# A change to a kernel

A Trainium2 kernel in raw Bass. Each change is traced through the code before it is run; then its result is given, and at the end why.

## The inputs

From the reference program:

~~~python
kernel_name = 'mk_metaformer_d2_conv_nchw128_r2_aad092'
~~~

The reference program's inputs, by name, type and shape:

~~~text
x: float32 [8, 64, 64, 64]
L0_conv_kernel_base: complex64 [513, 64, 64]
L0_ffn_router_w: float32 [64, 8]
L0_ffn_router_b: float32 [8]
L0_ffn_expert_w: float32 [8, 64, 64]
L0_ffn_expert_b: float32 [8, 64]
L1_conv_kernels: float32 [64, 1, 29, 29]
L1_ffn_router_w: float32 [64, 8]
L1_ffn_router_b: float32 [8]
L1_ffn_expert_w: float32 [8, 64, 64]
L1_ffn_expert_b: float32 [8, 64]
~~~

## The kernel

This version passes the check below. Parts that the changes do not touch are left out, as marked.

~~~python
from contextlib import ExitStack
import numpy as np
import concourse.bass as bass
from concourse import mybir
F32 = mybir.dt.float32
F16 = mybir.dt.float16
I32 = mybir.dt.int32
ALU = mybir.AluOpType
ACT = mybir.ActivationFunctionType
AX = mybir.AxisListType
B, C, H, W = 8, 64, 64, 64
P = 128
MODES = 32
NF = MODES // 2 + 1
NJ = 2 * NF
HI, WI = 8, 16
HB, WB = H // HI, W // WI
NT = HB * WB * B
BO, BP, B2 = 2, 2, 2
BH, BQ = 2, 4
KS = 29
NE = 8
KRING = 3
PITCH = 38
BY, BX = 6, 3
NBLOCK = BY * BX
TAPS = 2412
WINDOW = 1834
CENTRE = 31 * PITCH + 23
TAP_SCALE = 256.0
# ... lines 31 to 51 left out
        high = m.astype(np.float16)
# ... lines 53 to 55 left out
def metaformer(nc, x_chan, x_rows, x_tok, spec_pairs, spec_last, dft, dft16, inv_h, inv_c, ident, ident16,
               experts0, experts1, rank, taps, out):
    ctx = ExitStack()
    with ctx:
        def sb(name, cols, dt=F32):
            return ctx.enter_context(nc.sbuf_tensor(name, [P, cols], dt))
        def sem(name):
            return ctx.enter_context(nc.semaphore(name))
        pair = [ctx.enter_context(nc.psum_tensor(f"pair{i}", [P, 1024], F32)) for i in range(4)]
        bank = [pair[i // 2][:, 512 * (i % 2):512 * (i % 2) + 512] for i in range(8)]
        R1 = sb("R1", NT * C)
        X = sb("X", NT * C)
        R3 = sb("R3", 2 * 64 * P + 8 * P)
        XV = X[:, :].rearrange("p (t c) -> p t c", c=C)
# ... lines 70 to 95 left out
        ident_sb = sb("ident_sb", P)
        ident16_sb = sb("ident16_sb", P, F16)
        work = sb("work", 1480)
        stat = work[:, 0:384].rearrange("p (g k) -> p g k", k=6)
        piece_stat = [work[:, at:at + 384].rearrange("p (g k) -> p g k", k=6) for at in (0, 960)]
        small = [work[:, 384 + 64 * i:448 + 64 * i] for i in range(9)]
        tok_tmp = [work[:, 384 + 64 * i + 32:448 + 64 * i] for i in range(9)]
        wa = work[:, 960:1220].bitcast(F16)
# ... lines 104 to 110 stand in the diff
        prods = [r[:, at:at + 4 * 448].rearrange("p (t k) -> p t k", t=4)
                 for r, at in ((R3, 12288), (R3, 14336), (R1, 10240), (R3, 8192))]
        ident_scaled = inv_h_sb[:, 0:2 * P].bitcast(F32)
        quarter = [R1[:, 512 * i:512 * (i + 1)] for i in (24, 25, 26, 27, 0, 1, 2, 3)]
# ... lines 115 to 119 left out
        eps, minus_half_eps, three_halves, minus_half, eps_c, minus_half_eps_c, minus_half_c, scale_c = (
            rank_sb[:, NE + i:NE + i + 1] for i in range(8))
        taps_f32 = R1[:, 5120:5120 + TAPS]
        taps_16 = R1[:, 7680:7680 + TAPS // 2].bitcast(F16)
        taps_dram = nc.dram_tensor("taps_halves", [2, C, P, WINDOW], F16, kind="Internal")
        bands = [R3[:, WINDOW * i:WINDOW * (i + 1)].bitcast(F16).rearrange("p (s n) -> p s n", s=2)
# ... lines 126 to 138 stand in the diff
        dft_in = sem("dft_in")
# ... lines 140 to 178 left out
        stored = sem("stored")
        raw_in = sem("raw_in")
        weights_step = sem("weights_step")
        ones_ready = sem("ones_ready")
        ident_ready = sem("ident_ready")
        stats_ready = sem("stats_ready")
# ... lines 185 to 191 stand in the diff
        logits_ready = sem("logits_ready")
# ... lines 193 to 195 left out
        y_used = sem("y_used")
        half_ready = sem("half_ready")
        quarter_ready = sem("quarter_ready")
        sum_copied = sem("sum_copied")
        taps_in = sem("taps_in")
# ... lines 201 to 206 stand in the diff
        plane_low = sem("plane_low")
        bands_in = [sem(f"bands_in{i}") for i in range(4)]
        blocks_ready = sem("blocks_ready")
        low_blocks_ready = sem("low_blocks_ready")
        convolved = sem("convolved")
        conv_copied = sem("conv_copied")
        summed = sem("summed")
        CT = 32
        NCHUNK = NT // CT
        NPAIR = CT // 2
        EC = NE * C
# ... lines 218 to 233 stand in the diff
        PARTS_AT = (0, 1, 1, 3, 3, 4, 5, 7)
        SQUARE_AT, EXP_AT, ROOT_AT = 11, 12, 14
# ... lines 236 to 242 left out
        PIECE_STEPS = 10
        UNITS = ((0, 0, 32), (0, 32, 64), (1, 0, 32), (1, 32, 64), (2, 0, 64), (3, 0, 64))
        UNIT_AT = {0: 0, 4: 1, 8: 2, 12: 3, 16: 4, 24: 5}
# ... lines 246 to 251 stand in the diff
        NSTEP, PER_STEP = 8, 17
# ... lines 253 to 294 left out
        def _(sp):
# ... lines 296 to 343 left out
            sp.dma_start(raws_at[0], experts0).then_inc(raw_in, 16)
            sp.wait_ge(inv2, 32)
            for r in BLOCKS:
                sp.dma_start(taps_f32[r], taps).then_inc(taps_in, 16)
# ... lines 348 to 363 stand in the diff
                for i in range(4):
                    sp.wait_ge(blocks_ready, 4 * m + i + 1)
# ... lines 366 to 376 stand in the diff
            else:
                eng.wait_ge(inv2_read_v, g + 1 - sum(o < g for o in POOLED))
        @block.gpsimd
        def _(pool):
# ... lines 381 to 490 left out
            def add_again(layer, k, g):
# ... lines 492 to 494 left out
                if not (isinstance(k, int) and k == 0 and layer == 0):
# ... lines 496 to 501 stand in the diff
                    add_again(layer, k, g)
                    if ahead and g == CENTRE_AT:
                        centre_tokens(layer, k + 3, 1 - q)
                    if ahead and g == VAR_AT:
# ... lines 506 to 544 stand in the diff
                    token_newton(layer, k, k % 2)
# ... lines 546 to 548 left out
                for m in range(2):
                    expert_chunk(layer, 2 * m + 1, 1, True)
                    expert_chunk(layer, 2 * m + 2, 0, True)
                for k in range(5, NCHUNK):
# ... lines 553 to 560 stand in the diff
        @block.vector
        def _(dve):
            def root_step(i, sem, base, mean, rstd, tmp, stats, eps):
                s, dd, q, hv, t = tmp
                dve.wait_ge(sem, base + i)
                if i == 0:
                    dve.tensor_tensor(s, stats[:, :, 1], stats[:, :, 4], ALU.add)
# ... lines 568 to 574 stand in the diff
                    ins = dve.scalar_tensor_tensor(out=t, in0=dd, scalar=0.25, in1=q, op0=ALU.mult, op1=ALU.add)
# ... lines 576 to 611 left out
            def stats_part(layer, k, q, i):
                n = layer * NCHUNK + k
                if i == 0 and not (layer == 0 and isinstance(k, int) and k < 2):
                    dve.wait_ge(tok_step, (n - 2) * TOK_STEPS + 1)
                for t in range(4 * i, 4 * i + 4):
                    last = dve.bn_stats(stat[:, 32 * q + t, :], X[:, bass.ds(k * CT * C + t * C, C)])
                if i == 7:
                    last.then_inc(stats_ready, 1)
# ... lines 620 to 723 left out
            def low_parts(layer, k, j):
# ... lines 725 to 731 stand in the diff
                n = layer * NCHUNK + k
# ... lines 733 to 773 left out
            def weigh_pair(layer, k, q, p):
# ... lines 775 to 780 left out
                dve.tensor_tensor(pr.rearrange("p t (e c) -> p t e c", c=C),
                                  pair[p % 2][:, :].rearrange("p (t e c) -> p t e c", t=2, c=C)[:, :, 0:NE - 1, :],
                                  g.unsqueeze(3).to_broadcast([P, 2, NE - 1, C]), ALU.mult).then_inc(y_used, 1)
            def expert_chunk(layer, k, q, following, normed, ahead):
# ... lines 785 to 825 stand in the diff
                dve.tensor_tensor(low[:, at, :], plane[q].rearrange("p (c t) -> p c t", c=4), high[:, at, :],
                                  ALU.subtract).then_inc(plane_low, 1)
            def unpack(c, i, j):
                dve.wait_ge(bands_in[i], 16 * ((c - i) // 4 + 1) if isinstance(c, int) else 16 * c[1] + 16)
                n = c if isinstance(c, int) else c[0]
                if not isinstance(c, int) or c >= 2:
                    dve.wait_ge(convolved, n - 1)
                dve.tensor_copy(block_words(j, 0), band_words(i, 0)).then_inc(blocks_ready, 1)
            def add_channel(c, i):
                dve.wait_ge(convolved, c + 1)
# ... lines 836 to 850 stand in the diff
                plane_low_part(1, 1)
                with dve.Fori(1, GROUPS // 2) as m:
                    for h in range(2):
                        for i in range(4):
                            unpack((8 * m - 4 + 4 * h + i, 2 * m - 1 + h), i, i % 2)
                            add_channel(8 * m - 6 + 4 * h + i, (i + 2) % 4)
                            if i == 1:
                                plane_low_part(2 * m + h, h)
# ... lines 859 to 869 stand in the diff
                    dve.wait_ge(inv2, g + 1)
# ... lines 871 to 892 left out
            for layer in range(2):
                if layer:
                    for k in range(2):
# ... lines 896 to 913 stand in the diff
                    expert_chunk(layer, 2 * m + 2, 0, True, True, True)
# ... lines 915 to 920 left out
        def _(act):
# ... lines 922 to 1012 left out
            def square_gap(layer, k):
                base = (layer * NCHUNK + k) * TOK_STEPS
                act.wait_ge(tok_step, base + 1)
                act.activation(tok_tmp[3], tok_tmp[1], ACT.Square, scale=4.0).then_inc(tok_step, 1)
            def root_seed(layer, k):
                base = (layer * NCHUNK + k) * TOK_STEPS
                act.wait_ge(tok_step, base + 3)
                act.activation(tok_tmp[4], tok_tmp[3], ACT.Identity, bias=minus_half_eps, scale=-0.5 / C)
                act.activation(tok_tmp[5], tok_tmp[3], ACT.Ln, bias=eps, scale=1.0 / C).then_inc(tok_step, 1)
                act.wait_ge(tok_step, base + 4)
# ... lines 1023 to 1059 stand in the diff
            def exp_second(layer, k):
                n = layer * NCHUNK + k
                act.wait_ge(gate_step, n * GATE_STEPS + 7)
                act.activation(gs[6], gs[1], ACT.Exp, scale=1.0 / SCALE).then_inc(exped, 1)
                act.wait_ge(exped, 2 * n + 1)
                act.activation(gs[3], gs[6], ACT.Identity, bias=rank_sb[:, NE - 1:NE], scale=1.0).then_inc(exped, 1)
# ... lines 1066 to 1074 stand in the diff
                            if wanted and p == NORM_AT[j]:
# ... lines 1076 to 1084 left out
                    if following and p == EXP_AT:
# ... lines 1086 to 1091 stand in the diff
                if not isinstance(c, int) or c >= 2:
                    act.wait_ge(convolved, n - 1)
                act.copy(block_words(j, 1), band_words(i, 1)).then_inc(low_blocks_ready, 1)
            def plane_high_part(g, q):
# ... lines 1096 to 1101 stand in the diff
                    act.wait_ge(inv2, g + 1)
# ... lines 1103 to 1118 left out
            for layer in range(2):
                if layer:
# ... lines 1121 to 1158 stand in the diff
                    with act.Fori(1, GROUPS // 2) as m:
# ... lines 1160 to 1166 left out
        def _(pe):
# ... lines 1168 to 1264 left out
            for g in range(32):
# ... lines 1266 to 1274 left out
                mm.then_inc(inv1, 1)
            pe.wait_ge(inv1_low, 32)
# ... lines 1277 to 1285 stand in the diff
            def route(layer, k, q, j):
                n = layer * NCHUNK + k
                pe.wait_ge(parts_copied, n * 4 + j + 1)
                if j == 0 and not (layer == 0 and isinstance(k, int) and k == 0):
                    pe.wait_ge(gate_step, n * GATE_STEPS)
                for t in range(8 * j, 8 * j + 8):
                    dst = bank[6][:, t * NE:(t + 1) * NE]
                    pe.matmul(dst, u[q][:, t * P:(t + 1) * P], wa[:, EC:EC + NE], start=True, stop=False)
                    mm = pe.matmul(dst, vh[q][:, t * P:(t + 1) * P], wb[:, EC:EC + NE], start=False, stop=True)
                if j == 3:
                    mm.then_inc(logits_ready, 1)
            def expert_pair(layer, k, q, p):
                n = (layer * NCHUNK + k) * NPAIR + p
                if not (isinstance(k, int) and k == 0 and layer == 0 and p < 2):
                    pe.wait_ge(y_used, n - 1)
                for i in range(2):
                    t = 2 * p + i
                    dst = pair[p % 2][:, i * EC:i * EC + EW]
                    pe.matmul(dst, u[q][:, t * P:(t + 1) * P], wa[:, 0:EW], start=True, stop=False)
                    mm = pe.matmul(dst, vh[q][:, t * P:(t + 1) * P], wb[:, 0:EW], start=False, stop=True)
                mm.then_inc(y_ready, 1)
            def sum_octet(layer, k, q, o):
# ... lines 1308 to 1311 left out
                for i in range(2):
# ... lines 1313 to 1318 left out
                    for t in range(8 * o + 4 * i, 8 * o + 4 * i + 4):
                        dst = bank[7][:, C * (t - 8 * o):C * (t - 8 * o + 1)]
                        pe.matmul(dst, u[q][:, t * P:(t + 1) * P], wa[:, EW:EC], start=False, stop=False)
# ... lines 1322 to 1347 stand in the diff
                acc = bank[i][:, 0:NT].rearrange("p (y x b) -> p y x b", y=HB, x=WB)
# ... lines 1349 to 1375 left out
            for layer in range(2):
# ... lines 1377 to 1379 left out
                pe.wait_ge(ones_ready, 2 * (layer + 1))
                pe.wait_ge(ident_ready, 1)
                pe.wait_ge(weights_step, WEIGHT_STEPS * (layer + 1))
# ... lines 1383 to 1397 stand in the diff
                        channel(i, i, 0, False)
# ... lines 1399 to 1404 left out
    low = np.zeros((64, m.shape[1]), np.float32)
    low[0] = low[32] = b
# ... lines 1407 to 1417 left out
    last = kb[f ** 2 + (NF - 1) ** 2].transpose(2, 3, 0, 1)
# ... lines 1419 to 1443 left out
~~~

## The check

Each version is built for the chip and then run in the instruction-level simulator with its race detector on. The run must end, and the outputs must be finite and agree with the reference within bounds. A version can fail by a data race, a semaphore race, a deadlock, NaN or inf, wrong values, a read of memory that it has not written, or a refusal by the build. The simulator fills memory that was never written with NaN and refuses most reads of bytes that still belong to an earlier tile.

## Change 1, to the kernel above

~~~diff
--- before.py
+++ after.py
@@ -104,7 +104,7 @@
         wb = work[:, 1220:1480].bitcast(F16)
         u = [R3[:, 2048 * i:2048 * (i + 1)].bitcast(F16) for i in range(2)]
         vh = [R3[:, 4096 + 2048 * i:4096 + 2048 * (i + 1)].bitcast(F16) for i in range(2)]
-        xn = {j: R3[:, 8192 + 512 * j:8192 + 512 * (j + 1)] for j in (1, 3)}
+        xn = [R3[:, 8192 + 512 * j:8192 + 512 * (j + 1)] for j in range(4)]
         xn_psum = bank[5]
         parts = [R3[:, 10240 + 512 * i:10240 + 512 * (i + 1)].bitcast(F16) for i in range(4)]
         gate = [R3[:, 16384 + 256 * i:16640 + 256 * i] for i in range(2)]
@@ -126,13 +126,13 @@
                  for i in range(4)]
         o = 4 * WINDOW
         blocks = [R3[:, o + NBLOCK * P * i:o + NBLOCK * P * (i + 1)].bitcast(F16).rearrange(
-            "p (s y x m) -> p s y x m", s=2, y=BY, x=BX) for i in range(2)]
+            "p (s y x m) -> p s y x m", s=2, y=BY, x=BX) for i in (1, 0)]
         o += 2 * NBLOCK * P
         plane = [R3[:, o + 1024 * i:o + 1024 * (i + 1)] for i in range(2)]
         o += 2048
         stat_all = R1[:, 14336:14336 + NT * 6].rearrange("p (t k) -> p t k", k=6)
-        o += NT * 6
-        wide = [R3[:, o + NT * i:o + NT * (i + 1)] for i in range(7)]
+        plane_shift, plane_root = work[:, 0:NT], work[:, NT:2 * NT]
+        plane_tmp = [R1[:, 5120 + NT * i:5120 + NT * (i + 1)] for i in range(5)]
         high = R1[:, 0:NT * C // 2].bitcast(F16).rearrange("p (c t) -> p c t", c=C)
         low = R1[:, NT * C // 2:NT * C].bitcast(F16).rearrange("p (c t) -> p c t", c=C)
         const_in = sem("const_in")
@@ -185,7 +185,6 @@
         tok_step = sem("tok_step")
         tok_normed = sem("tok_normed")
         across = sem("across")
-        tok_normed_p = sem("tok_normed_p")
         tok_high = sem("tok_high")
         tok_low = sem("tok_low")
         parts_copied = sem("parts_copied")
@@ -201,6 +200,14 @@
         taps_step = sem("taps_step")
         taps_out = sem("taps_out")
         plane_step = sem("plane_step")
+        early_measured = sem("early_measured")
+        early_step = sem("early_step")
+        first_step = sem("first_step")
+        first_high = sem("first_high")
+        first_low = sem("first_low")
+        last_summed = sem("last_summed")
+        last_copied = sem("last_copied")
+        tok_normed_v = sem("tok_normed_v")
         plane_centred = sem("plane_centred")
         plane_normed = sem("plane_normed")
         plane_high = sem("plane_high")
@@ -218,16 +225,24 @@
         SCALE = 64.0
         WEIGHT_STEPS = 7
         EW = (NE - 1) * C
-        TAPS_STEPS = 3
+        TAPS_STEPS = 2
         ROOT_STEPS = 13
-        PLANE_STEPS = 1 + ROOT_STEPS
+        PLANE_STEPS = 2 * (1 + ROOT_STEPS)
+        EARLY, LATE = 120, 240
+        EARLY_STEPS = 10
         TOK_STEPS = 10
         GROUPS = C // 4
         GATE_STEPS = 15
         NQUAD = NPAIR // 2
         NOCT = NPAIR // 4
         NORM_AT, LOW_AT, TURN_AT, ROUTE_AT = (4, 8, 12, 0), (6, 10, 14, 2), (9, 13, 1, 5), (0, 1, 3, 7)
-        FIRST_ROUTE = (2, 3, 4, 7)
+        FIRST_ROUTE = (2, 5, 7, 9)
+        START_NORMS = {1: (1, 2), 3: (1, 3), 5: (2, 0), 8: (2, 1), 12: (2, 2)}
+        START_LOWS = {1: (1, 1), 3: (1, 2), 5: (1, 3), 7: (2, 0), 10: (2, 1), 14: (2, 2)}
+        START_TURNS = {0: (1, 0), 3: (1, 1), 5: (1, 2), 7: (1, 3), 9: (2, 0), 13: (2, 1)}
+        START_GATES = {9: (0, 1), 10: (2, 3), 11: (4, 5), 12: (6, 7), 13: (8, 9), 14: (10, 11), 15: (12, 13, 14)}
+        START_PARTS = (2, 3, 4, 4, 5, 6, 7, 8)
+        START_EXP = 13
         NORM_AHEAD, LOW_AHEAD, TURN_AHEAD = 3, 3, 2
         SUM_AT, COPY_AT, SUM_LAG = 0, 1, 2
         GATES_AT = {8: (0, 1), 9: (2, 3), 10: (4, 5), 11: (6, 7), 12: (8, 9), 13: (10, 11), 14: (12, 13, 14)}
@@ -246,6 +261,7 @@
         ROOT_FROM = {0: 1, 4: 2, 8: 3, 12: 4, 20: 5}
         FIRST_H = 27
         HALF_PAIRS = ((0, 0), (0, 1), (1, 0))
+        ONES = float(np.array([1.0, 1.0], np.float16).view(np.float32)[0])
         BLOCKS = (slice(0, 64), slice(64, 128))
         DOWN1, DOWN2 = 1.0 / 64, 1.0 / 64
         SYMMETRIC = [(a, b) for a in range(16) for b in range(a, 16)]
@@ -348,16 +364,18 @@
             sp.wait_ge(taps_step, TAPS_STEPS)
             for p in range(P):
                 at = (WI - 1 - p // HI) * PITCH + HI - 1 - p % HI
-                sp.wait_ge(y_used, 4 + 7 * p // 8)
+                sp.wait_ge(y_used, 12 + 2 * p // 3)
                 sp.dma_start(taps_dram[:, :, p, :].rearrange("s c n -> (s c) n"),
                              taps_16[:, at:at + WINDOW]).then_inc(taps_out, 16)
             sp.wait_ge(taps_out, P * 16)
-            sp.wait_ge(sum_copied, NOCT * NCHUNK)
             def load_bands(c, i):
                 src = bass.AP(taps_dram[:, :, :, :].tensor, c * P * WINDOW,
                               [[WINDOW, P], [C * P * WINDOW, 2], [1, WINDOW]])
                 sp.dma_start(bands[i], src).then_inc(bands_in[i], 16)
-            for i in range(4):
+            sp.wait_ge(summed, NOCT * (NCHUNK - 1))
+            load_bands(0, 0)
+            sp.wait_ge(summed, NOCT * NCHUNK)
+            for i in range(1, 4):
                 load_bands(i, i)
             sp.dma_start(raws_at[1], experts1).then_inc(raw_in, 16)
             with sp.Fori(0, C // 4 - 1) as m:
@@ -366,11 +384,19 @@
                     sp.wait_ge(low_blocks_ready, 4 * m + i + 1)
                     load_bands(4 * m + 4 + i, i)
             sp.wait_ge(conv_copied, C)
-            for i in range(2 * NCHUNK):
+            def store(tile, tiles):
+                at = slice(tile * C, (tile + tiles) * C)
+                sp.dma_start(out[:, at], X[:, at]).then_inc(stored, 16)
+            for i in range(2 * NCHUNK - 1):
                 sp.wait_ge(sum_copied, NOCT * NCHUNK + (i + 1) * NOCT // 2)
-                at = slice(i * CT * C // 2, (i + 1) * CT * C // 2)
-                sp.dma_start(out[:, at], X[:, at]).then_inc(stored, 16)
-            sp.wait_ge(stored, 2 * NCHUNK * 16)
+                store(i * CT // 2, CT // 2)
+            sp.wait_ge(sum_copied, 2 * NOCT * NCHUNK - 1)
+            store(NT - 16, 8)
+            sp.wait_ge(last_copied, 2)
+            store(NT - 8, 4)
+            sp.wait_ge(sum_copied, 2 * NOCT * NCHUNK)
+            store(NT - 4, 4)
+            sp.wait_ge(stored, (2 * NCHUNK + 2) * 16)
         def group_added(eng, g):
             if g in POOLED:
                 eng.wait_ge(inv2_read_p, POOLED.index(g) + 1)
@@ -496,6 +522,33 @@
                     pool.wait_ge(summed, (layer * NCHUNK + k - 1) * NOCT + g // 2 + 1)
                 w = quarter[g].rearrange("p (t k) -> p t k", t=4)
                 pool.tensor_tensor(w, pr[:, :, 192:320], pr[:, :, 320:448], ALU.add).then_inc(quarter_ready, 1)
+            def early_root(part):
+                at = slice(0, EARLY)
+                stats = stat_all[:, at, :]
+                shift, root = plane_shift[:, at], plane_root[:, at]
+                total, gap, spread, t, seed = (m[:, at] for m in plane_tmp)
+                if part == 0:
+                    pool.wait_ge(early_measured, 1)
+                    pool.wait_ge(taps_out, P * 16)
+                    pool.tensor_tensor(total, stats[:, :, 1], stats[:, :, 4], ALU.add)
+                    pool.tensor_tensor(gap, stats[:, :, 1], stats[:, :, 4], ALU.subtract)
+                    pool.tensor_tensor(spread, stats[:, :, 2], stats[:, :, 5], ALU.add).then_inc(early_step, 1)
+                elif part == 1:
+                    pool.wait_ge(early_step, 2)
+                    pool.tensor_tensor(spread, gap, spread, ALU.add).then_inc(early_step, 1)
+                elif part == 2:
+                    pool.wait_ge(early_step, 5)
+                    pool.tensor_tensor(shift, total, minus_half.to_broadcast([P, EARLY]), ALU.mult)
+                    pool.tensor_tensor(t, seed, seed, ALU.mult).then_inc(early_step, 1)
+                elif part == 3:
+                    pool.wait_ge(early_step, 6)
+                    pool.tensor_tensor(t, t, gap, ALU.mult).then_inc(early_step, 1)
+                elif part == 4:
+                    pool.wait_ge(early_step, 7)
+                    pool.tensor_tensor(t, t, three_halves.to_broadcast([P, EARLY]), ALU.add).then_inc(early_step, 1)
+                elif part == 5:
+                    pool.wait_ge(early_step, 8)
+                    pool.tensor_tensor(root, seed, t, ALU.mult).then_inc(early_step, 1)
             def expert_chunk(layer, k, q, ahead):
                 for g in range(NQUAD):
                     add_quad(layer, k, g)
@@ -506,39 +559,33 @@
                         token_variance(layer, k + 3, 1 - q)
                     if ahead and g == NEWTON_AT:
                         token_newton(layer, k + 3, 1 - q)
+                    if layer == 0 and k == NCHUNK - 2 and g >= 5:
+                        early_root(g - 5)
+                    if layer == 0 and k == NCHUNK - 1 and g < 3:
+                        early_root(g + 3)
             def normalise_plane(g, q):
                 if not isinstance(g, int) or g >= 2:
                     pool.wait_ge(plane_low, g - 1)
                 src = XV[:, :, bass.ds(4 * g, 4)].rearrange("p t c -> p c t")
                 dst = plane[q].rearrange("p (c t) -> p c t", c=4)
-                mean, root = (m.unsqueeze(1).to_broadcast([P, 4, NT]) for m in wide[0:2])
-                pool.tensor_tensor(dst, src, mean, ALU.subtract).then_inc(plane_centred, 1)
-                pool.wait_ge(plane_centred, g + 1)
+                shift, root = (m.unsqueeze(1).to_broadcast([P, 4, NT]) for m in (plane_shift, plane_root))
+                pool.tensor_tensor(dst, src, shift, ALU.add).then_inc(plane_centred, 1)
+                pool.wait_ge(plane_centred, g)
+                if isinstance(g, int):
+                    pool.wait_ge(plane_normed, 1)
                 pool.tensor_tensor(dst, dst, root, ALU.mult).then_inc(plane_normed, 1)
             for layer in range(2):
                 if layer:
-                    pool.wait_ge(convolved, C)
+                    pool.wait_ge(blocks_ready, C)
+                    pool.wait_ge(low_blocks_ready, C)
+                for q in range(2):
+                    pool.memset(vh[q][64:128, :].bitcast(F32), ONES).then_inc(ones_ready, 1)
+                    pool.wait_ge(ones_ready, 2 * layer + q + 1)
+                if layer:
+                    pool.wait_ge(conv_copied, C)
                     centre_tokens(1, 0, 0)
                     token_variance(1, 0, 0)
                     token_newton(1, 0, 0)
-                    pool.wait_ge(tok_step, (NCHUNK + 1) * TOK_STEPS)
-                for q in range(2):
-                    if layer and q:
-                        pool.wait_ge(tok_normed_p, 2)
-                    pool.memset(vh[q][64:128, :], 1.0).then_inc(ones_ready, 1)
-                    pool.wait_ge(ones_ready, 2 * layer + q + 1)
-                    if layer:
-                        j = 2 * q + 1
-                        if q == 0:
-                            pool.wait_ge(tok_low, NCHUNK * 4)
-                        dst = xn[j].rearrange("p (t c) -> p t c", c=C)
-                        at = slice(8 * j, 8 * j + 8)
-                        root, shift = small[1][:, at], small[0][:, at]
-                        pool.tensor_tensor(dst, XV[:, at, :], root.unsqueeze(2).to_broadcast([P, 8, C]), ALU.mult
-                                           ).then_inc(tok_normed_p, 1)
-                        pool.wait_ge(tok_normed_p, 2 * q + 1)
-                        pool.tensor_tensor(dst, dst, shift.unsqueeze(2).to_broadcast([P, 8, C]), ALU.add
-                                           ).then_inc(tok_normed_p, 1)
                 for k in (1, 2):
                     centre_tokens(layer, k, k % 2)
                     token_variance(layer, k, k % 2)
@@ -553,8 +600,7 @@
                     expert_chunk(layer, k, k % 2, False)
                 if layer == 0:
                     pool.wait_ge(plane_step, PLANE_STEPS)
-                    for g in range(2):
-                        normalise_plane(g, g)
+                    normalise_plane(1, 1)
                     with pool.Fori(1, GROUPS // 2) as m:
                         normalise_plane(2 * m, 0)
                         normalise_plane(2 * m + 1, 1)
@@ -568,7 +614,7 @@
                     dve.tensor_tensor(dd, stats[:, :, 1], stats[:, :, 4], ALU.subtract)
                     ins = dve.tensor_tensor(q, stats[:, :, 2], stats[:, :, 5], ALU.add)
                 elif i == 1:
-                    dve.tensor_scalar(mean, s, 0.5, None, ALU.mult)
+                    dve.tensor_scalar(mean, s, -0.5, None, ALU.mult)
                     dve.tensor_scalar(q, q, 1.0 / C, eps, ALU.mult, ALU.add)
                     ins = dve.tensor_tensor(dd, dd, dd, ALU.mult)
                 elif i == 2:
@@ -725,7 +771,7 @@
                 n = (layer * NCHUNK + k) * 4 + j
                 dve.wait_ge(tok_high, n + 1)
                 pp = parts[j].rearrange("p (t s c) -> p t s c", s=2, c=C)
-                src = xn[j] if layer and isinstance(k, int) and k == 0 and j % 2 == 1 else xn_psum
+                src = xn[j] if layer and k == 0 else xn_psum
                 dve.tensor_tensor(pp[:, :, 1, :], src.rearrange("p (t c) -> p t c", c=C), pp[:, :, 0, :],
                                   ALU.subtract).then_inc(tok_low, 1)
             def gate_part(layer, k, q, i):
@@ -785,41 +831,67 @@
                 dve.wait_ge(gate_step, (layer * NCHUNK + k + 1) * GATE_STEPS)
                 for p in range(NPAIR):
                     weigh_pair(layer, k, q, p)
-                    if isinstance(k, int) and k == 0 and p == 0:
-                        low_parts(layer, 1, 2)
+                    if k == 0:
+                        if layer and p < 2:
+                            for i in range(4 + 2 * p, 6 + 2 * p):
+                                stats_part(layer, 2, 0, i)
+                        if p in START_LOWS:
+                            low_parts(layer, *START_LOWS[p])
+                        for i in range(8):
+                            if p == START_PARTS[i]:
+                                stats_part(layer, 3, 1, i)
+                        for i in START_GATES.get(p, ()):
+                            gate_part(layer, 1, 1, i)
+                        if not layer and p == 13:
+                            taps_low()
+                        continue
                     if following and p in LOW_AT[LOW_AHEAD:]:
                         low_parts(layer, k + 1, LOW_AT.index(p))
                     for i in range(8):
                         if ahead and p == PARTS_AT[i]:
                             stats_part(layer, k + 3, 1 - q, i)
-                    if not layer and isinstance(k, int) and k == NCHUNK - 2 and p < 8:
-                        plane_stats(8 * p, 8 * p + 8)
-                    if not layer and isinstance(k, int) and k == 0 and 7 <= p < 7 + TAPS_STEPS:
-                        taps_part(p - 7)
-                    if not layer and isinstance(k, int) and k == NCHUNK - 1:
-                        plane_stats(64 + 8 * p, 72 + 8 * p)
+                    if not layer and k == NCHUNK - 3 and p < 12:
+                        plane_stats(4 * p, 4 * p + 4)
+                    if not layer and k == NCHUNK - 2 and p < 8:
+                        plane_stats(48 + 9 * p, 57 + 9 * p)
+                    if not layer and k == NCHUNK - 1 and p < 15:
+                        plane_stats(EARLY + 8 * p, EARLY + 8 * p + 8)
                     if following and p in GATES_AT:
                         for i in GATES_AT[p]:
                             gate_part(layer, k + 1, 1 - q, i)
                     if normed and p in LOW_AT[:LOW_AHEAD]:
                         low_parts(layer, k + 2, LOW_AT.index(p))
-            def taps_part(i):
-                if i == 0:
-                    dve.wait_ge(taps_in, 32)
-                    ins = dve.tensor_scalar(taps_f32, taps_f32, TAP_SCALE, None, ALU.mult)
-                elif i == 1:
-                    dve.wait_ge(taps_step, 1)
-                    ins = dve.tensor_copy(taps_16, taps_f32)
+            def taps_low():
+                dve.wait_ge(taps_step, 1)
+                r = BLOCKS[1]
+                dve.scalar_tensor_tensor(out=taps_16[r], in0=taps_f32[r], scalar=TAP_SCALE, in1=taps_16[r],
+                                         op0=ALU.mult, op1=ALU.subtract).then_inc(taps_step, 1)
+            def plane_stats(lo, hi):
+                if hi == NT - 4:
+                    dve.wait_ge(last_copied, 1)
                 else:
-                    dve.wait_ge(taps_step, 2)
-                    ins = dve.tensor_tensor(taps_16[BLOCKS[1]], taps_f32[BLOCKS[1]], taps_16[BLOCKS[1]], ALU.subtract)
-                ins.then_inc(taps_step, 1)
-            def plane_stats(lo, hi):
-                dve.wait_ge(sum_copied, -(-hi // 8))
+                    dve.wait_ge(sum_copied, -(-hi // 8))
                 for t in range(lo, hi):
                     last = dve.bn_stats(stat_all[:, t, :], XV[:, t, :])
-                if hi == NT:
+                if hi == EARLY:
+                    last.then_inc(early_measured, 1)
+                if hi in (LATE, NT):
                     last.then_inc(plane_step, 1)
+            def first_plane(i, lo, hi):
+                src = XV[:, :, lo:hi].rearrange("p t c -> p c t")
+                dst = plane[0].rearrange("p (c t) -> p c t", c=4)[:, lo:hi, :]
+                m = plane_root if i else plane_shift
+                m = m.unsqueeze(1).to_broadcast([P, hi - lo, NT])
+                if i:
+                    dve.wait_ge(first_step, 1 if lo == 0 else 3)
+                    last = dve.tensor_tensor(dst, dst, m, ALU.mult)
+                else:
+                    last = dve.tensor_tensor(dst, src, m, ALU.add)
+                last.then_inc(plane_normed if lo and i else first_step, 1)
+            def first_plane_low(lo, hi):
+                dve.wait_ge(first_high if lo == 0 else plane_high, 1)
+                dve.tensor_tensor(low[:, lo:hi, :], plane[0].rearrange("p (c t) -> p c t", c=4)[:, lo:hi, :],
+                                  high[:, lo:hi, :], ALU.subtract).then_inc(plane_low if lo else first_low, 1)
             def plane_low_part(g, q):
                 dve.wait_ge(plane_high, g + 1)
                 at = bass.ds(4 * g, 4)
@@ -836,15 +908,29 @@
                 xt = XV[:, :, bass.ds(c, 1)].rearrange("p t c -> p (t c)")
                 dve.scalar_tensor_tensor(out=xt, in0=bank[i][:, 0:NT], scalar=1.0 / TAP_SCALE, in1=xt,
                                          op0=ALU.mult, op1=ALU.add).then_inc(conv_copied, 1)
+            def plane_roots(lo, hi, base):
+                at = slice(lo, hi)
+                for i in range(ROOT_STEPS):
+                    root_step(i, plane_step, base, plane_shift[:, at], plane_root[:, at], [m[:, at] for m in plane_tmp],
+                              stat_all[:, at, :], 1e-6)
             def convolution():
                 dve.wait_ge(taps_out, P * 16)
-                for lo in range(192, NT, 8):
-                    plane_stats(lo, lo + 8)
-                for i in range(ROOT_STEPS):
-                    root_step(i, plane_step, 1, wide[0], wide[1], wide[2:7], stat_all, 1e-6)
-                for i in range(2):
-                    unpack(i, i, i)
-                plane_low_part(0, 0)
+                plane_roots(EARLY, LATE, 1)
+                dve.wait_ge(quarter_ready, NQUAD * NCHUNK)
+                unpack(0, 0, 0)
+                plane_stats(LATE, NT - 8)
+                plane_stats(NT - 8, NT - 4)
+                plane_stats(NT - 4, NT)
+                plane_roots(LATE, NT, 2 + ROOT_STEPS)
+                dve.wait_ge(plane_step, PLANE_STEPS)
+                dve.wait_ge(early_step, 9)
+                first_plane(0, 0, 1)
+                first_plane(1, 0, 1)
+                first_plane(0, 1, 4)
+                first_plane_low(0, 1)
+                first_plane(1, 1, 4)
+                unpack(1, 1, 1)
+                first_plane_low(1, 4)
                 for i in range(2, 4):
                     unpack(i, i, i % 2)
                     add_channel(i - 2, i - 2)
@@ -859,11 +945,23 @@
                 for i in range(4):
                     unpack(C - 4 + i, i, i % 2)
                     add_channel(C - 6 + i, (i + 2) % 4)
+                    for n in range(2 * i, min(2 * i + 2, WEIGHT_STEPS)):
+                        weights_part(1, n)
                 for i in range(2, 4):
                     add_channel(C - 4 + i, i)
-                for i in range(WEIGHT_STEPS):
-                    weights_part(1, i)
                 dve.wait_ge(conv_copied, C)
+            def normalise_first(j, i):
+                at = slice(8 * j, 8 * j + 8)
+                dst = xn[j].rearrange("p (t c) -> p t c", c=C)
+                if i == 0:
+                    if j == 0:
+                        dve.wait_ge(tok_step, (NCHUNK + 1) * TOK_STEPS)
+                    last = dve.tensor_tensor(dst, XV[:, at, :], small[1][:, at].unsqueeze(2).to_broadcast([P, 8, C]),
+                                             ALU.mult)
+                else:
+                    dve.wait_ge(tok_normed_v, 2 * j + 1)
+                    last = dve.tensor_tensor(dst, dst, small[0][:, at].unsqueeze(2).to_broadcast([P, 8, C]), ALU.add)
+                last.then_inc(tok_normed_v, 1)
             dve.wait_ge(x_in, 64)
             for g in range(32):
                 if g not in POOLED:
@@ -896,18 +994,20 @@
                         for i in range(8):
                             stats_part(1, k, k, i)
                     for j in range(4):
-                        low_parts(1, 0, j)
-                        if j == 1:
-                            for i in range(8):
-                                stats_part(1, 2, 0, i)
+                        normalise_first(j, 0)
+                        normalise_first(j, 1)
+                        if j:
+                            low_parts(1, 0, j - 1)
+                    low_parts(1, 0, 3)
+                    for i in range(4):
+                        stats_part(1, 2, 0, i)
                 group_added(dve, 31)
                 group_added(dve, POOLED[-1])
                 dve.wait_ge(weights_step, (layer + 1) * WEIGHT_STEPS)
                 for i in range(GATE_STEPS):
                     gate_part(layer, 0, 0, i)
-                    if i == 7:
+                    if i == 8:
                         low_parts(layer, 1, 0)
-                low_parts(layer, 1, 1)
                 expert_chunk(layer, 0, 0, True, True, True)
                 for m in range(2):
                     expert_chunk(layer, 2 * m + 1, 1, True, True, True)
@@ -1023,37 +1123,36 @@
                 act.activation(tok_tmp[6], tok_tmp[5], ACT.Exp, scale=-0.5).then_inc(tok_step, 1)
             def normalise(layer, k, q, j, tiles=range(8)):
                 n = layer * NCHUNK + k
-                startup = layer and isinstance(k, int) and k == 0
-                by_pool = startup and j % 2 == 1
                 if 0 in tiles:
                     if j == 0:
                         act.wait_ge(tok_step, (n + 1) * TOK_STEPS)
-                    if by_pool:
-                        act.wait_ge(tok_normed_p, j + 1)
-                    elif layer or j or not (isinstance(k, int) and k == 0):
-                        act.wait_ge(tok_low, n * 4 + (j - 1 if startup and j else j))
-                for t in range(0) if by_pool else tiles:
+                    if layer or j or k:
+                        act.wait_ge(tok_low, n * 4 + j)
+                for t in tiles:
                     at = 8 * j + t
                     last = act.activation(xn_psum[:, t * C:(t + 1) * C], X[:, bass.ds(k * CT * C + at * C, C)],
                                           ACT.Identity, bias=small[2 * q][:, at:at + 1],
                                           scale=small[2 * q + 1][:, at:at + 1])
                 if 7 not in tiles:
                     return
-                if not by_pool:
-                    last.then_inc(tok_normed, 1)
-                if layer or not (isinstance(k, int) and k == 0):
+                last.then_inc(tok_normed, 1)
+                if layer or k:
                     act.wait_ge(across, n * 4 + j - 3)
-                if not by_pool:
-                    missing = 0 if not layer else j // 2 if startup else 2
-                    act.wait_ge(tok_normed, n * 4 + j + 1 - missing)
+                act.wait_ge(tok_normed, n * 4 + j + 1 - 4 * layer)
+                take_high(j, xn_psum)
+            def take_high(j, src):
                 act.copy(parts[j].rearrange("p (t s c) -> p t s c", s=2, c=C)[:, :, 0, :],
-                         (xn[j] if by_pool else xn_psum).rearrange("p (t c) -> p t c", c=C)).then_inc(tok_high, 1)
+                         src.rearrange("p (t c) -> p t c", c=C)).then_inc(tok_high, 1)
+            def high_first(j):
+                act.wait_ge(tok_normed_v, 2 * j + 2)
+                act.wait_ge(across, NCHUNK * 4 + j - 3)
+                take_high(j, xn[j])
             def copy_parts(layer, k, q, j):
                 n = (layer * NCHUNK + k) * 4 + j
                 act.wait_ge(across, n + 1)
                 if layer or not isinstance(k, int) or k >= 2:
                     act.wait_ge(summed, (layer * NCHUNK + k - 2) * NOCT + j + 1)
-                src = bank[4]
+                src = bank[4 + j % 2] if layer and k == 0 else bank[4]
                 at = slice(8 * j * P, 8 * (j + 1) * P)
                 act.copy(u[q][:, at].bitcast(F32), src)
                 act.copy(vh[q][0:64, at].bitcast(F32), src[0:64]).then_inc(parts_copied, 1)
@@ -1066,9 +1165,56 @@
             def copy_sum(layer, k, o):
                 act.wait_ge(summed, (layer * NCHUNK + k) * NOCT + o + 1)
                 act.mul(X[:, bass.ds((k * NOCT + o) * 512, 512)], bank[7], 1.0 / SCALE).then_inc(sum_copied, 1)
+            def copy_last(layer, i):
+                at = (NT - 8 + 4 * i) * C
+                if i == 0:
+                    act.wait_ge(last_summed, layer + 1)
+                    act.mul(X[:, at:at + 256], bank[7][:, 0:256], 1.0 / SCALE).then_inc(last_copied, 1)
+                else:
+                    act.wait_ge(summed, (layer + 1) * NCHUNK * NOCT)
+                    act.mul(X[:, at:at + 256], bank[5][:, 0:256], 1.0 / SCALE).then_inc(sum_copied, 1)
+            def early_seed(part):
+                gap, spread, t, seed = (m[:, 0:EARLY] for m in plane_tmp[1:5])
+                if part == 0:
+                    act.wait_ge(early_step, 1)
+                    act.activation(gap, gap, ACT.Square, scale=4.0).then_inc(early_step, 1)
+                else:
+                    act.wait_ge(early_step, 3)
+                    act.activation(gap, spread, ACT.Identity, bias=minus_half_eps_c, scale=-0.5 / C)
+                    act.activation(t, spread, ACT.Ln, bias=eps_c, scale=1.0 / C).then_inc(early_step, 1)
+                    act.wait_ge(early_step, 4)
+                    act.activation(seed, t, ACT.Exp, scale=-0.5).then_inc(early_step, 1)
+            def taps_high():
+                act.wait_ge(taps_in, 32)
+                act.mul(taps_16, taps_f32, TAP_SCALE).then_inc(taps_step, 1)
+            def start_chunk(layer):
+                for p in range(NPAIR):
+                    if p % 4 == COPY_AT and p >= 4 * SUM_LAG:
+                        copy_sum(layer, 0, p // 4 - SUM_LAG)
+                    if p in START_NORMS:
+                        k, j = START_NORMS[p]
+                        normalise(layer, k, k % 2, j, range(0, 4))
+                    if p - 1 in START_NORMS:
+                        k, j = START_NORMS[p - 1]
+                        normalise(layer, k, k % 2, j, range(4, 8))
+                    if p in START_TURNS:
+                        k, j = START_TURNS[p]
+                        copy_parts(layer, k, k % 2, j)
+                    if p == 1:
+                        square_gap(layer, 2)
+                    if p == 2:
+                        root_seed(layer, 2)
+                    if not layer and p == 10:
+                        taps_high()
+                    if p == SQUARE_AT:
+                        square_gap(layer, 3)
+                    if p == START_EXP:
+                        exp_second(layer, 1)
+                    if p == ROOT_AT:
+                        root_seed(layer, 3)
             def expert_chunk(layer, k, q, following, normed, ahead):
                 for p in range(NPAIR):
-                    if p % 4 == COPY_AT and not (isinstance(k, int) and k == 0 and p < 4 * SUM_LAG):
+                    if p % 4 == COPY_AT:
                         copy_sum(layer, k, p // 4 - SUM_LAG)
                     for ahead_by, wanted, js in ((1, following, (3,)), (2, normed, (0, 1, 2))):
                         for j in js:
@@ -1086,6 +1232,8 @@
                         exp_second(layer, k + 1)
                     if ahead and p == ROOT_AT:
                         root_seed(layer, k + 3)
+                    if layer == 0 and k == NCHUNK - 2 and p in (13, 15):
+                        early_seed(p // 15)
             def unpack_low(c, i, j):
                 act.wait_ge(bands_in[i], 16 * ((c - i) // 4 + 1) if isinstance(c, int) else 16 * c[1] + 16)
                 n = c if isinstance(c, int) else c[0]
@@ -1096,6 +1244,13 @@
                 act.wait_ge(plane_normed, g + 1)
                 act.copy(high[:, bass.ds(4 * g, 4), :], plane[q].rearrange("p (c t) -> p c t", c=4)
                          ).then_inc(plane_high, 1)
+            def first_plane_high(lo, hi):
+                if lo == 0:
+                    act.wait_ge(first_step, 2)
+                else:
+                    act.wait_ge(plane_normed, 1)
+                act.copy(high[:, lo:hi, :], plane[0].rearrange("p (c t) -> p c t", c=4)[:, lo:hi, :]
+                         ).then_inc(plane_high if lo else first_high, 1)
             for g in range(32):
                 if g in POOLED:
                     n = POOLED.index(g)
@@ -1121,38 +1276,35 @@
                     act.wait_ge(conv_copied, C)
                     square_gap(1, 0)
                     root_seed(1, 0)
-                    normalise(1, 0, 0, 0)
-                    normalise(1, 0, 0, 1)
+                    high_first(0)
+                    high_first(1)
                     copy_parts(1, 0, 0, 0)
-                    normalise(1, 0, 0, 2)
+                    high_first(2)
                     copy_parts(1, 0, 0, 1)
-                    normalise(1, 0, 0, 3)
+                    square_gap(1, 1)
+                    high_first(3)
                     copy_parts(1, 0, 0, 2)
-                    square_gap(1, 1)
+                    root_seed(1, 1)
                     copy_parts(1, 0, 0, 3)
-                    root_seed(1, 1)
                     normalise(1, 1, 1, 0)
-                square_gap(layer, 2)
                 exp_second(layer, 0)
-                root_seed(layer, 2)
                 normalise(layer, 1, 1, 1)
-                copy_parts(layer, 1, 1, 0)
-                normalise(layer, 1, 1, 2)
-                copy_parts(layer, 1, 1, 1)
-                expert_chunk(layer, 0, 0, True, True, True)
+                start_chunk(layer)
                 for m in range(2):
                     expert_chunk(layer, 2 * m + 1, 1, True, True, True)
                     expert_chunk(layer, 2 * m + 2, 0, True, True, True)
                 expert_chunk(layer, 5, 1, True, True, False)
                 expert_chunk(layer, 6, 0, True, False, False)
                 expert_chunk(layer, 7, 1, False, False, False)
-                for o in range(NOCT - SUM_LAG, NOCT):
-                    copy_sum(layer, NCHUNK - 1, o)
+                copy_sum(layer, NCHUNK - 1, NOCT - 2)
+                copy_last(layer, 0)
+                copy_last(layer, 1)
                 if layer == 0:
-                    act.wait_ge(taps_out, P * 16)
-                    plane_high_part(0, 0)
+                    act.wait_ge(quarter_ready, NQUAD * NCHUNK)
                     unpack_low(0, 0, 0)
+                    first_plane_high(0, 1)
                     unpack_low(1, 1, 1)
+                    first_plane_high(1, 4)
                     plane_high_part(1, 1)
                     unpack_low(2, 2, 0)
                     unpack_low(3, 3, 1)
@@ -1277,9 +1429,10 @@
             def turn_tokens(layer, k, q, j):
                 n = (layer * NCHUNK + k) * 4 + j
                 pe.wait_ge(tok_low, n + 1)
-                if not (isinstance(k, int) and k == 0 and layer == 0 and j == 0):
-                    pe.wait_ge(parts_copied, n)
-                out_ = bank[4].bitcast(F16)
+                start = layer and k == 0
+                if n:
+                    pe.wait_ge(parts_copied, n - 1 if start else n)
+                out_ = bank[4 + j % 2 if start else 4].bitcast(F16)
                 for t in range(8):
                     mm = pe.transpose(out_[:, t * P:(t + 1) * P], parts[j][:, t * P:(t + 1) * P], ident16_sb[:, :])
                 mm.then_inc(across, 1)
@@ -1322,26 +1475,50 @@
                         mm = pe.matmul(dst, vh[q][:, t * P:(t + 1) * P], wb[:, EW:EC], start=False,
                                        stop=(t % 4 == 3))
                 mm.then_inc(summed, 1)
+            def sum_last(layer):
+                n = (layer + 1) * NCHUNK * NOCT - 1
+                pe.wait_ge(sum_copied, n)
+                for i in range(2):
+                    dst = bank[7 - 2 * i]
+                    w = quarter[(2 * NOCT - 2 + i) % 8].rearrange("p (t j c) -> p t j c", t=4, c=C)
+                    pe.matmul(dst[:, 0:256], ident_scaled, X[:, (NT - 8 + 4 * i) * C:(NT - 4 + 4 * i) * C],
+                              start=True, stop=False)
+                    for t in range(4):
+                        at = (CT - 8 + 4 * i + t) * P
+                        pe.matmul(dst[:, C * t:C * (t + 1)], u[1][:, at:at + P], wa[:, EW:EC], start=False, stop=False)
+                        pe.matmul(dst[:, C * t:C * (t + 1)], vh[1][:, at:at + P], wb[:, EW:EC], start=False, stop=False)
+                    pe.wait_ge(quarter_ready, 2 * n + 1 + i)
+                    for j in range(2):
+                        mm = pe.matmul(dst[:, 0:256], ident_sb[:, :], w[:, :, j, :], start=False, stop=(j == 1))
+                    mm.then_inc(summed if i else last_summed, 1)
+            def start_chunk(layer):
+                for p in range(NPAIR):
+                    if p % 4 == SUM_AT and p >= 4 * SUM_LAG:
+                        sum_octet(layer, 0, 0, p // 4 - SUM_LAG)
+                    expert_pair(layer, 0, 0, p)
+                    if p in START_TURNS:
+                        k, j = START_TURNS[p]
+                        turn_tokens(layer, k, k % 2, j)
+                    if p in FIRST_ROUTE:
+                        route(layer, 1, 1, FIRST_ROUTE.index(p))
             def expert_chunk(layer, k, q, following, normed):
                 for p in range(NPAIR):
-                    if p % 4 == SUM_AT and not (isinstance(k, int) and k == 0 and p < 4 * SUM_LAG):
+                    if p % 4 == SUM_AT:
                         o = p // 4 - SUM_LAG
                         sum_octet(layer, k if o >= 0 else k - 1, q if o >= 0 else 1 - q, o % NOCT)
                     expert_pair(layer, k, q, p)
-                    first = isinstance(k, int) and k == 0
-                    if first and p < TURN_AHEAD:
-                        turn_tokens(layer, 1, 1, p)
                     if following and p in TURN_AT[TURN_AHEAD:]:
                         turn_tokens(layer, k + 1, 1 - q, TURN_AT.index(p))
                     if normed and p in TURN_AT[:TURN_AHEAD]:
                         turn_tokens(layer, k + 2, q, TURN_AT.index(p))
-                    routes = FIRST_ROUTE if first else ROUTE_AT
-                    if following and p in routes:
-                        route(layer, k + 1, 1 - q, routes.index(p))
+                    if following and p in ROUTE_AT:
+                        route(layer, k + 1, 1 - q, ROUTE_AT.index(p))
             offsets = [(0, 0)] + [(y, x) for x in (-1, 0, 1) for y in range(-2, 3) if (y, x) != (0, 0)]
             def channel(c, i, group, later):
                 pe.wait_ge(blocks_ready, c + 1)
-                if i == 0:
+                if not later and i == 0:
+                    pe.wait_ge(first_low, 1)
+                elif i == 0 or (not later and i == 1):
                     pe.wait_ge(plane_low, group + 1)
                 if later:
                     pe.wait_ge(conv_copied, c - 3)
@@ -1383,15 +1560,15 @@
                 for j in range(4):
                     route(layer, 0, 0, j)
                 group_added(pe, 31)
-                expert_chunk(layer, 0, 0, True, True)
+                start_chunk(layer)
                 for m in range(2):
                     expert_chunk(layer, 2 * m + 1, 1, True, True)
                     expert_chunk(layer, 2 * m + 2, 0, True, True)
                 expert_chunk(layer, 5, 1, True, True)
                 expert_chunk(layer, 6, 0, True, False)
                 expert_chunk(layer, 7, 1, False, False)
-                for o in range(NOCT - SUM_LAG, NOCT):
-                    sum_octet(layer, NCHUNK - 1, 1, o)
+                sum_octet(layer, NCHUNK - 1, 1, NOCT - 2)
+                sum_last(layer)
                 if layer == 0:
                     pe.wait_ge(y_used, NCHUNK * NPAIR)
                     for i in range(4):
~~~

### Trace

1. The hunks, in order.
- `xn` becomes four R3 buffers at 8192 + 512j.
- `blocks` is listed for `i in (1, 0)`. `wide` becomes `plane_shift`/`plane_root` in `work` and `plane_tmp` in R1 at 5120.
- Semaphores: `tok_normed_p` is dropped; `early_*`, `first_*`, `last_*` and `tok_normed_v` are added. New constants: `TAPS_STEPS` 2, `PLANE_STEPS` 28, `EARLY` 120, `LATE` 240, the START tables, `ONES`.
- SP: slower taps throttle, band 0 loaded earlier, finer final stores.
- Pool: `early_root`; `normalise_plane` adds a negated mean and starts at group 1; the `vh` ones memsets move ahead of the `conv_copied` wait.
- DVE: negated mean, chunk 0 schedule, `taps_low`, split plane statistics, `first_plane`, `normalise_first`, weights moved into the last convolution trips.
- ACT: `high_first`, `copy_last`, `early_seed`, `taps_high`, `start_chunk`, `first_plane_high`.
- PE: banks 4 and 5 alternate in layer 1 chunk 0; `sum_last`; `start_chunk`; channel waits on `first_low`.

2. Layout of R3 in fp32 words. `u[0]` is 0..2048, `u[1]` 2048..4096, `vh[0]` 4096..6144, `vh[1]` 6144..8192. `bands[i]` is 1834i..1834(i+1), so the four end at 7336. Each block buffer has 18·128 = 2304 words. With `for i in (1, 0)`, `blocks[0]` is 9640..11944 and `blocks[1]` is 7336..9640. `plane` is 11944..13992.

3. Does the early band load hit live data? `load_bands(0, 0)` writes 0..1834, inside `u[0]`, after `sp.wait_ge(summed, NOCT * (NCHUNK - 1))`, that is 28. Chunk 6 is the last layer 0 user of `u[0]`, and its last octet gives 28. Closed. `unpack(0, 0, 0)` writes `blocks[0]` at 9640 up, clear of `vh[1]`, which the last sums may still read. It does overlap the product buffer at R3 8192..9984, and `dve.wait_ge(quarter_ready, NQUAD * NCHUNK)` and its ACT twin stand before the unpack. Closed; this is what the swap serves.

4. Plane statistics counts. Chunk 5 gives tiles 0..48; chunk 6 gives 48 + 9p, and p = 7 ends at 120, so `early_measured` reaches 1. Chunk 7 gives 120 + 8p, and p = 14 ends at 240, so `plane_step` is 1. Thirteen root steps give 14, the statistics to NT give 15, and the second root base is `2 + ROOT_STEPS` = 15, ending at 28. That equals `PLANE_STEPS`. Closed.

5. `early_step`: pool 1, ACT square 2, pool 3, ACT Ln 4, ACT Exp 5, pool 6, 7, 8, 9. The waits 1, 2, 3, 4, 5, 6, 7, 8 fit, and DVE waits 9. Pool runs parts 0 to 2 at g = 5..7 of chunk 6 and 3 to 5 at g = 0..2 of chunk 7; ACT runs at p = 13 and 15 of chunk 6. `plane_tmp` overlaps `taps_f32`, and part 0 waits `taps_out` for all P DMAs. The last throttle is 12 + 254//3 = 96 pairs, reached by the end of chunk 5. No cycle.

6. First group handoff. `first_step`: shift 1, multiply 2, the second shift 3; the waits are 1, 2 (ACT), 3. `plane_normed` gets its first count from DVE, and Pool's group 1 waits for it before its own increment. `plane_centred` starts at group 1 and is waited at g. `first_low` serves channel 0 and `plane_low` ≥ 1 serves channel 1. Counts agree.

7. The moved memsets in layer 1. Pool now runs:
`pool.wait_ge(blocks_ready, C)`, `pool.wait_ge(low_blocks_ready, C)`, then `pool.memset(vh[q][64:128, :].bitcast(F32), ONES)`, and only afterwards `pool.wait_ge(conv_copied, C)`. The removed wait was `pool.wait_ge(convolved, C)`.
For q = 0 the write is 4096..6144 on partitions 64..127. That lies in bands 2 and 3, whose last reads are the unpacks of channels 62 and 63, counted by the two semaphores at 64. Closed for q = 0.

8. For q = 1 the write is 6144..8192. Is anything there still read? 6144..7336 is band 3, already unpacked. 7336..8192, 856 words, is `blocks[1]`. In the s-major rearrange, s = 0 takes the first 1152 words, so these are first-half words of the block.
The last trips of DVE are `unpack(C - 4 + i, i, i % 2)`; i = 3 puts channel 63 in j = 1. `blocks_ready` = 64 says that this block has just been filled. PE takes the same event as its start: `pe.wait_ge(blocks_ready, c + 1)` with c = 63. The matmuls of channel 63 therefore read the block after the very increment that releases Pool.

9. Does another wait put the memset behind the convolution? Pool's earlier code ends with `normalise_plane` of group 15, which waits `plane_low` 14 at most, long before channel 63. Between the two memsets only `ones_ready` 2·layer + q + 1 = 3 is waited, and the Pool memset of `vh[0]` raises it itself. `unpack(63)` waits `convolved` ≥ 62, which covers channels 0 to 61 only. `conv_copied` ≥ 64 comes after both memsets. Nothing orders the `vh[1]` memset after channel 63's matmuls.
The body of `block_words` and the operand lines of `channel` are left out. If they used the other buffer for j = 1, channel 62 would own 7336..9640, and `convolved` ≥ 62 does not cover it either. The finding thus holds for either mapping, given that a convolution block uses all 128 partitions as `P`-row bands and blocks do.

10. Timing: the release comes at the start of channel 63's work at the latest, and possibly during channel 62's. The channel applies many block offsets over two halves into a 256-column accumulator, so its reads last while Pool does two 2048-word memsets. The Trainium skill's overview says that engines run in parallel and synchronise only through semaphores, so unsynchronised access to one memory is a real hazard. Overlap is expected, with fp16 ones written into the block.

11. Remaining places. The memset operand is fp32 in SBUF on Pool, and the packed pair of fp16 ones is finite: legal. `normalise_first` waits `tok_step`, then `tok_normed_v` 2j + 1; `high_first` waits 2j + 2; `low_parts` reads `xn[j]` after `tok_high`. `tok_normed` loses four counts in layer 1, matched by `- 4 * layer`. `sum_last` uses bank 5 after the xn_psum readers; quarter counts 2n + 1 and 2n + 2 fit two per octet. Stores: 15 + 3 = 18 DMAs match `2 * NCHUNK + 2`. `taps_step` ends at 2.

12. Forecast: the counts of the new semaphores close, so no hang is expected. The fault is the Pool memset of `vh[1]`, partitions 64..127, words 7336..8192, against PE reads of the last convolution block in `blocks[1]`. The race detector should report it at the end of layer 0's convolution, ahead of any wrong values.

Verdict before the run: it fails with a data race (chance of passing: 8 in 100).

### Result

The version failed with a data race.

~~~text
RaceCondition: Single-core race (core 0)
WRITE(R3) without proper synchronization with prior op READ(R3) which is PE instruction #7070, but this WRITE is only synchronized with PE instructions through #7024.
Prior Instruction I-11774 :  PE Matmult out=[dt.float32@pair1_set+512:[[1024, 128], [1, 256]]] in=[dt.float16@R1_set:R[PE_tmp_11772][[32768, 128], [1, 256]], dt.float16@R3_set+15568:[[34816, 128], [1, 128]]] start_tensor_calc=True stop_tensor_calc=False tile_size=(128, 128) tile_position=(0, 0) 
Current Instruction I-1242 :  PL Memset wait:S[ones_ready]>=3 out=[dt.float32@R3_set+1120256:[[17408, 64], [1, 2048]]] mode=Const constant=1006648320  update:S[ones_ready]++1
~~~

## Trying a fix

Steps 8 and 9 found this: the PL Memset at `ones_ready`>=3 is `vh[1]`; the PE Matmult reads fp16 offset 15568, word 7784, inside the block at 7336. Pool's q = 1 memset needs `convolved` at C; the q = 0 one does not.

~~~diff
--- before.py
+++ after.py
@@ -580,4 +580,6 @@
                     pool.wait_ge(low_blocks_ready, C)
                 for q in range(2):
+                    if layer and q:
+                        pool.wait_ge(convolved, C)
                     pool.memset(vh[q][64:128, :].bitcast(F32), ONES).then_inc(ones_ready, 1)
                     pool.wait_ge(ones_ready, 2 * layer + q + 1)
~~~

With `convolved` at C every convolution read of the block buffers is over before `vh[1]` is written, while `vh[0]` is still filled early. No count changes, and channel 63 needs nothing from Pool after group 15, so no cycle arises. What remains is the layer 1 start, which the failing run did not finish: alternating banks and `normalise_first`. Their printed waits close, but left-out lines could hide another race. Chance of passing: 82 in 100.

The patched version failed with a data race.

~~~text
RaceCondition: Single-core race (core 0)
WRITE(pair2) without proper synchronization with prior op READ(pair2) which is Activation instruction #691, but this WRITE is only synchronized with Activation instructions through #690.
Prior Instruction I-5925 : ACT TensorCopy wait:S[summed]>=28 out=[dt.float32@R3_set+1536:[[17408, 128], [1, 512]]] in=[dt.float32@pair2_set+512:[[1024, 128], [1, 512]]] 
Current Instruction I-5929 : ACT Activation wait:S[tok_low]>=36 out=[dt.float32@pair2_set+512:[[1024, 128], [1, 64]]] in=[dt.float32@X_set+2048:[[16384, 128], [1, 64]], dt.float32@work_set+512:[[1480, 128], [1, 1]], dt.float32@work_set+576:[[1480, 128], [1, 1]], 0] func=ActivationFunctionType.Identity 
~~~

### A second try, on top of the first

The memset race is gone and a second fault, hidden by it, shows. The prior I-5925, ACT #691, is the first copy of `copy_parts(1, 0, 0, 3)`: word 1536 of `u[0]`, source pair2+512, bank 5. Change 1 set it off with `src = bank[4 + j % 2] if layer and k == 0 else bank[4]`. Next, `normalise(1, 1, 1, 0)` writes `xn_psum`, the same bank, as I-5929. Its waits, `tok_step` 100 and `tok_low` 36, are met by events that do not follow that copy; ACT's order alone is not accepted, so only #690 is covered. The second copy raises `parts_copied` to 36, which ACT never awaits here. Waiting for that between the two calls orders both reads and keeps the alternating banks; j = 1 is covered by the transpose's `parts_copied` 34.

~~~diff
--- before.py
+++ after.py
@@ -1289,4 +1289,5 @@
                     root_seed(1, 1)
                     copy_parts(1, 0, 0, 3)
+                    act.wait_ge(parts_copied, NCHUNK * 4 + 4)
                     normalise(1, 1, 1, 0)
                 exp_second(layer, 0)
~~~

Layer 0 leaves `parts_copied` at 32 and the four copies of layer 1 chunk 0 bring it to 36, all issued by ACT before the wait, so it is met and no cycle arises. Later bank 5 writes follow `tok_low` 37 and up, which come after the reads. The rest of layer 1 repeats layer 0's schedule, which ran; the new chunk 0 statistics order and the final stores are the remaining risk. Chance of passing: 83 in 100.

The patched version passed the check.

The passing run bears out both waits together, not the second alone; the patched version was not run on a chip. Both faults are cured. The `vh[1]` memset gives up its overlap with the last channels; `vh[0]` keeps its early place, and the alternating banks stay. The first try's "Their printed waits close" is false: the second message shows `bank[5]` reused without one. The first try rests on a left-out line, the increment of `convolved`; that it counts finished channels is read from `add_channel`, which waits for `c + 1` before it reads the bank.

## Why change 1 failed

The rule is the overview page's: engines order their accesses only through semaphores. A count of filled blocks lets the last reader start and cannot show that it has finished. Before the change, `pool.wait_ge(convolved, C)` stood ahead of both memsets.

The second fault's rule comes from its message: an earlier ACT read must also be covered, by a wait or an explicit drain, before the check accepts ACT's overwrite. Before the change `copy_parts` read `bank[4]` throughout, while `normalise` wrote `bank[5]`, so the two calls shared no bank.

A chip would be exposed to the memset race too: the overview page calls unsynchronised concurrent access to one memory a real hazard, and fp16 ones could replace unread operands. Both accesses of the second fault are ACT's own, in program order, and nothing printed shows whether a chip would get them wrong.

The trace in hindsight. Steps 7 to 9 decided the first fault, and step 8 reached the reported pair. Step 9 left the mapping of `block_words` and `channel` open because those lines are left out; the message's word 7784 and its output `pair1_set+512`, which is `bank[3]`, settle it together: a channel with `i` = 3 reads `blocks[1]`.

The second fault was missed. Step 11 follows `normalise_first` to `low_parts`, and `sum_last` into bank 5, but does not pair `copy_parts(1, 0, 0, 3)` with the next write of `xn_psum`.

Step 10 is false in "the release comes at the start of channel 63's work at the latest": Pool also waits `low_blocks_ready` at 64, an ACT count, while the printed first wait of `channel` is `blocks_ready`, so release can follow that start. Step 8's "the very increment that releases Pool" leaves out the same ACT count.

Step 1 is false in "slower taps throttle": the new wait starts later, at 12 pairs against 4, but rises by 2/3 of a pair per DMA against 7/8 and ends at 96 against 115. The patched version keeps the new counts and ends, which agrees with the forecast of no hang.

To carry over. When a change moves an overwrite ahead of a consumer-done wait, or a read onto a shared buffer, map the written words onto every live buffer, and check that the overwrite waits for a count that comes after the last reader's finish, directly or through other waits, and not only for the fill that lets that reader start. The second message shows that the check can ask this even when reader and writer share an engine.
